# A change to a kernel

A Trainium2 kernel in raw Bass. Each change is traced through the code before it is run; then its result is given, and at the end why.

## The inputs

From the reference program:

~~~python
kernel_name = 'mk_seq_postln_d1_jaxref_r8_70a0e4'
~~~

The reference program's inputs, by name, type and shape:

~~~text
L0_attn_states: float32 [8, 256, 128]
L0_attn_Wq: float32 [128, 1024]
L0_attn_bq: float32 [1024]
L0_attn_Wk: float32 [128, 1024]
L0_attn_bk: float32 [1024]
L0_attn_Wv: float32 [128, 1024]
L0_attn_bv: float32 [1024]
L0_attn_Wo: float32 [1024, 128]
L0_attn_bo: float32 [128]
L0_ffn_centroids: float32 [8, 128]
L0_ffn_ln_g: float32 [8, 128]
L0_ffn_ln_b: float32 [8, 128]
L0_ffn_w1: float32 [8, 512, 128]
L0_ffn_b1: float32 [8, 512]
L0_ffn_w2: float32 [8, 128, 512]
L0_ffn_b2: float32 [8, 128]
~~~

## The kernel

This version passes the check below. Parts that the changes do not touch are left out, as marked.

~~~python
import math
from contextlib import ExitStack
import concourse.bass as bass
from concourse import mybir
from concourse.alu_op_type import AluOpType as ALU
ACT = mybir.ActivationFunctionType
AX = mybir.AxisListType
F32 = mybir.dt.float32
F32R = mybir.dt.float32r
BF16 = mybir.dt.bfloat16
F16 = mybir.dt.float16
I32 = mybir.dt.int32
U32 = mybir.dt.uint32
P = 128
EPS = 1e-5
BLOCK_TILES = 4
BLOCK = BLOCK_TILES * P
# ... lines 18 to 24 left out
def value_units(k):
    if k < 0:
        return (0, 1)
    if k < 5:
        return ((2, 3), (4,), (5,), (6,), (7, 8))[k]
    return (k + 4,)
def bank_plan(groups):
    last = groups // 8 - 1
    plan = [("q", 0), ("k", 0)] + [("v", m) for m in value_units(-1)]
    for k in range(groups):
# ... lines 35 to 38 left out
        plan += [("v", m) for m in value_units(k) if m < groups]
# ... lines 40 to 51 left out
WORK_BANKS = 2
# ... lines 53 to 55 left out
def attention_moe(nc, x, Wq, bq, Wk, bk, Wv, bv, Wo, bo, cen, ln_g, ln_b, w1, b1, w2, b2, out):
    B, S, D = x.shape
    HD = Wq.shape[1]
# ... lines 59 to 61 left out
    C = HD // P
    BLOCKS = N // BLOCK
# ... lines 64 to 66 left out
    WBC = F + FK + 2
    SLOTS = E * N + PAD_TILES * P
    assert (S, D, DH * 2, C, BLOCK) == (2 * P, P, P, 8, 2 * S)
    slots = nc.dram_tensor("slots", [SLOTS, ROW], F32, kind="Internal").ap()
    x_rows = x.rearrange("b s d -> (b s) d")
    out_rows = out.rearrange("b s d -> (b s) d")
    with ExitStack() as ctx:
        def sb(name, shape, dt=F32):
            return ctx.enter_context(nc.sbuf_tensor(name, shape, dt))
        def sem(name):
            return ctx.enter_context(nc.semaphore(name))
        ps_scores = ctx.enter_context(nc.psum_tensor("ps_scores", [P, 3, 512], F32))
        ps_ctx = ctx.enter_context(nc.psum_tensor("ps_ctx", [P, 2, 512], F32))
        ps_work = ctx.enter_context(nc.psum_tensor("ps_work", [P, WORK_BANKS, 512], F32))
        ps_proj = ctx.enter_context(nc.psum_tensor("ps_proj", [P, 512], F32))
        EX = BLOCK_TILES * DV
        beside = ps_ctx[:, :, EX:EX + P]
        beside_aff = ps_ctx[:, 0, EX + P:EX + P + BLOCK_TILES * E]
        beside_rank = ps_ctx[:, 1, EX + P:EX + P + BLOCK_TILES * E]
        ps_down = [ps_scores[:, 2, 0:D], ps_proj[:, 0:D]]
# ... lines 87 to 93 stand in the diff
        upto = sb("upto", [P, E, E])
        tile_ids = sb("tile_ids", [P, TILES])
# ... lines 96 to 102 stand in the diff
        xT_lo = sb("xT_lo", [P, 2, BLOCK], F32R)
        w_hi = [sb(f"w_hi{n}", [P, HD], F32R) for n in range(4)]
        w_lo = [sb(f"w_lo{n}", [P, HD], F32R) for n in range(4)]
        w2T = sb("w2T", [P, E * F])
        qT, kT, v32 = (w2T[:, n * 2 * BLOCK:(n + 1) * 2 * BLOCK].rearrange("p (a c) -> p a c", a=2) for n in range(3))
        v_hi = sb("v_hi", [P, BLOCK_TILES, 2 * C, DV], F16)
        v_lo = sb("v_lo", [P, BLOCK_TILES, 2 * C, DH], F16)
        p_hi = sb("p_hi", [P, 2, 3 * BLOCK], F16)
        p_lo = sb("p_lo", [P, 2, 3 * BLOCK], F16)
        log_factor = sb("log_factor", [P, 1])
        probs = sb("probs", [P, 2, 3 * BLOCK])
        rden = sb("rden", [P, 2, BLOCK_TILES, 1])
        ctxn = sb("ctxn", [P, 2, BLOCK_TILES, 2, DH])
# ... lines 116 to 122 stand in the diff
        squares = sb("squares", [P, 2, BLOCK_TILES, 1])
        roots = sb("roots", [P, 2, BLOCK_TILES, 1])
        rvar = sb("rvar", [P, BLOCK_TILES, 1])
        inner = sb("inner", [P, BLOCK_TILES, 1])
        minus_half = sb("minus_half", [P, 2, BLOCK_TILES, 1])
        ones32 = sb("ones32", [P, P])
        gate = sb("gate", [P, BLOCK_TILES, 1])
        both = sb("both", [P, BLOCK_TILES, 1])
        pay = sb("pay", [P, BLOCK_TILES, ROW])
        pay_last = sb("pay_last", [P, BLOCK_TILES, ROW])
        yT = sb("yT", [P, 2, BLOCK])
        cenT = sb("cenT", [P, E])
        aff = sb("aff", [P, BLOCK_TILES, E])
        top = sb("top", [P, BLOCK_TILES, 1])
        best = sb("best", [P, BLOCK_TILES, E])
        best_id = sb("best_id", [P, BLOCK_TILES, E])
        first = sb("first", [P, BLOCK_TILES, 1])
        exp_neg = sb("exp_neg", [P, BLOCK_TILES, 1])
        exp_one = sb("exp_one", [P, BLOCK_TILES, 1])
        chosen = sb("chosen", [P, BLOCK_TILES, E], BF16)
# ... lines 143 to 152 left out
        stage = wb[:, 0:4 * HD]
# ... lines 154 to 170 left out
            return free[side][:, at:taken[side]].rearrange("p (a d) -> p a d", a=parts)
        wst = over_weights(0, RING, WBC)
        xx = over_weights(0, RING, D)
        fin = over_weights(0, RING, D)
        xg = over_weights(1, LOADS, ROW)
        hin = over_weights(1, 2, P)
        hT = over_weights(1, 2, FK * P)
        fy = over_weights(1, 2, D)
        fz = over_weights(1, 2, D)
        sd3 = sb("sd3", [P, 2, 1])
        st3 = sb("st3", [P, 2, 6])
        mv3 = sb("mv3", [P, 2, 2])
        rs3 = sb("rs3", [P, 2, 1])
        eps = sb("eps", [P, 1])
        consts_ready = sem("consts_ready")
        memset_done = sem("memset_done")
        ident_ready = sem("ident_ready")
        w_hi_ready = [[sem(f"w_hi_ready{n}_{h}") for h in range(2)] for n in range(3)]
        wout_hi_ready = sem("wout_hi_ready")
        x_loaded = [sem(f"x_loaded{n}") for n in range(2)]
# ... lines 191 to 198 stand in the diff
        first_x_turned = sem("first_x_turned")
        small_ready = sem("small_ready")
        slots_filled = sem("slots_filled")
# ... lines 202 to 208 stand in the diff
        work_filled = [sem(f"work_filled{b}") for b in range(WORK_BANKS)]
        work_drained = [sem(f"work_drained{b}") for b in range(WORK_BANKS)]
        scores_ready = sem("scores_ready")
        head_scored = sem("head_scored")
        exp_done = sem("exp_done")
        probs_masked = sem("probs_masked")
# ... lines 215 to 220 stand in the diff
        xT_split = sem("xT_split")
        yT_ready = sem("yT_ready")
        xsum_ready = sem("xsum_ready")
        aff_taken = sem("aff_taken")
        pay_ready = sem("pay_ready")
        cT_hi_ready = sem("cT_hi_ready")
        proj_filled = sem("proj_filled")
        proj_drained = sem("proj_drained")
        var_ready = sem("var_ready")
        rstd_ready = sem("rstd_ready")
        mvout_ready = sem("mvout_ready")
        sdout_ready = sem("sdout_ready")
        top_ready = sem("top_ready")
        expneg_ready = sem("expneg_ready")
        chosen_ready = sem("chosen_ready")
        seen_ready = sem("seen_ready")
        slot_ready = sem("slot_ready")
        scatter_begun = sem("scatter_begun")
        scattered = sem("scattered")
        turned = sem("turned")
# ... lines 241 to 256 left out
        GROUPS = 8 * BLOCKS
        plan = bank_plan(GROUPS)
        slots_of = slot_plan(BLOCKS)
        slots_before = [sum(len(v) for at, v in slots_of.items() if at < k) for k in range(GROUPS + 1)]
        place_in_plan = {what: at for at, what in enumerate(plan)}
        def work(kind, n):
            at = place_in_plan[(kind, n)]
            return at % WORK_BANKS, at // WORK_BANKS + 1
        def wait(eng, s, value):
            if value > 0:
                eng.wait_ge(s, value)
        def table_row(n, engine, most, tiles=TILES):
            _, values = nc.values_load_multi_w_load_instructions(
                table[0:1, n, 0:tiles], engines=(engine,), min_val=0, max_val=most,
                skip_runtime_bounds_check_because="the table's values are clamped to the experts' and slots' ranges")
            return values
        BQ, BK, BO, B1, LG, LB, CEN = 0, C, 2 * C, 2 * C + 1, 2 * C + 1 + E * FK, 2 * C + 1 + E * FK + E, 2 * C + 1 + E * FK + 2 * E
        SMALL = CEN + E
        N_SMALL = 5
        HALF = HD // 2
        block = ctx.enter_context(nc.Block())
        @block.sync
        def _(sp):
            x_tiles = x_rows.rearrange("(t p) d -> p t d", p=P)
            sp.dma_start(x_all[:, 0:BLOCK_TILES, :], x_tiles[:, 0:BLOCK_TILES, :]).then_inc(x_loaded[0], 16)
            for h in range(2):
                if h == 1:
                    sp.wait_ge(memset_done, 1)
                    for row, n, src in ((BO, 1, bo.rearrange("(c p) -> c p", p=P)), (B1, E * FK, b1.rearrange("e (k p) -> (e k) p", p=P)),
                                        (LG, E, ln_g), (LB, E, ln_b), (CEN, E, cen)):
                        sp.dma_start(small_rows[row:row + n, :], src).then_inc(small_loaded, 16)
# ... lines 288 to 295 stand in the diff
            sp.wait_ge(exp_done, 2)
            sp.dma_start(w1n[:].rearrange("p (e k) d -> p e k d", e=E),
                         w1.rearrange("e (k p) d -> p e k d", p=P)).then_inc(wffn_loaded, 16)
            sp.dma_start(w2n[:], w2.rearrange("e d f -> d e f")).then_inc(wffn_loaded, 16)
            sp.dma_start(b2_all[:].rearrange("p e d -> p (e d)"),
                         b2.rearrange("e d -> (e d)").partition_broadcast(P)).then_inc(wffn_loaded, 16)
            sp.wait_ge(consts_ready, 1)
            tiles = SLOTS // P
            per = tiles // 4
            view = slots.rearrange("(n p) c -> p n c", p=P)
            for n in range(4):
                sp.dma_start(view[:, n * per:(n + 1) * per, :],
                             fill[:].unsqueeze(1).broadcast_to([P, per, ROW])).then_inc(slots_filled, 16)
            sp.wait_ge(table_ready, 1)
            experts = table_row(0, mybir.EngineType.SP, E - 1)
            def load_weights(j):
                if j >= RING:
                    sp.wait_ge(hT_ready, FK * (j - RING + 1))
                sp.dma_start(wst[:, j % RING, :], wb[:, bass.ds(experts[j] * WBC, WBC)]).then_inc(wst_loaded[j % RING], 16)
            def load_rows(j):
                if j >= LOADS:
                    sp.wait_ge(stored[j % LOADS], 16 * (j // LOADS))
                sp.dma_start(xg[:, j % LOADS, :], slots[bass.ds(rows[j], P), :]).then_inc(slots_loaded[j % LOADS], 16)
            sp.wait_ge(turn_drained, 2 * E)
            load_weights(0)
            load_weights(1)
            rows = table_row(1, mybir.EngineType.SP, SLOTS - P)
            sp.wait_ge(scattered, 16 * BLOCKS * BLOCK_TILES)
            for j in range(2, TILES):
                load_weights(j)
                if j + 2 < TILES:
                    load_rows(j + 2)
        @block.gpsimd
        def _(pool):
            count = [0]
            def link(ins):
                count[0] += 1
                ins.then_inc(pool_step, 1)
                pool.wait_ge(pool_step, count[0])
            pool.memset(small_rows[:], 0.0).then_inc(memset_done, 1)
# ... lines 336 to 342 stand in the diff
            link(pool.memset(ones[:], 1.0))
            link(pool.affine_select(out=before[:], in_=ones[:], compare_op=ALU.is_gt, fill=0.0, base=0,
                                    pattern=[[1, P]], channel_multiplier=-1))
            pool.iota(region[:], pattern=[[N, E]], base=0, channel_multiplier=0, allow_small_or_imprecise_dtypes=True)
            pool.iota(ids_below[:], pattern=[[1, E]], base=-E, channel_multiplier=0, allow_small_or_imprecise_dtypes=True)
            pool.iota(thresholds[:], pattern=[[P, 16]], base=0, channel_multiplier=0, allow_small_or_imprecise_dtypes=True)
            pool.iota(tile_ids[:], pattern=[[1, TILES]], base=0, channel_multiplier=0, allow_small_or_imprecise_dtypes=True)
            pool.iota(token_f[:], pattern=[[P, BLOCK_TILES]], base=0, channel_multiplier=1, allow_small_or_imprecise_dtypes=True)
            link(pool.memset(upto[:], 1.0))
            link(pool.affine_select(out=upto[:], in_=upto[:], compare_op=ALU.is_ge, fill=0.0, base=0,
                                    pattern=[[1, E], [-1, E]], channel_multiplier=0))
            link(pool.memset(v_hi[:, :, :, DH:DV], VALUE_FACTOR))
            link(pool.memset(log_factor[:], math.log(PROB_FACTOR)))
            link(pool.memset(pay[:], 0.0))
            link(pool.memset(pay_last[:], 0.0))
# ... lines 358 to 364 stand in the diff
                    pool.wait_ge(exp_done, 2 * g + part + 1)
                    v = probs[:, par, start:end].rearrange("p (n q) -> p n q", q=step)[:, :, 0:P]
                    pool.affine_select(out=v, in_=v, compare_op=ALU.is_ge, fill=0.0, base=0,
                                       pattern=[[0, 4], [1, P]], channel_multiplier=-1).then_inc(probs_masked, 1)
            def root(b):
                pool.wait_ge(var_ready, b + 1)
                pool.tensor_tensor(roots[:], squares[:], minus_half[:], ALU.pow).then_inc(rstd_ready, 1)
            def sum_xT(b):
                wait(pool, aff_taken, b - 1)
                pool.wait_ge(xT_split, 2 * (b + 1))
                pool.tensor_tensor(yT[:, b % 2, :], xT_hi[:, b % 2, :].bitcast(F32), xT_lo[:, b % 2, :].bitcast(F32),
                                   ALU.add).then_inc(xsum_ready, 1)
            def add_attn(b):
                pool.wait_ge(xsum_ready, b + 1)
                pool.wait_ge(proj_drained, b + 1)
                pool.tensor_tensor(yT[:, b % 2, :], yT[:, b % 2, :], aT[:], ALU.add).then_inc(yT_ready, 1)
            def scatter(b, t):
                if b == 0 and t == 0:
                    pool.wait_ge(slots_filled, 64)
                pool.wait_ge(slot_ready, b + 1)
# ... lines 385 to 388 left out
            for k in range(GROUPS):
# ... lines 390 to 399 left out
            for t in range(BLOCK_TILES):
                scatter(BLOCKS - 2, t)
            root(BLOCKS - 1)
            for t in range(BLOCK_TILES):
                scatter(BLOCKS - 1, t)
                if t == 2:
                    pool.nop().then_inc(scatter_begun, 1)
            for j in range(TILES):
                pool.wait_ge(fin_ready, j + 1)
                pool.indirect_dma_start(out_rows, bass.IndirectOffsetOnAxis(
                    ap=xg.bitcast(U32)[:, j % LOADS, TOKEN:TOKEN + 1], axis=0), fin[:, j % RING, :], None,
                    bounds_check=N - 1, oob_is_err=False).then_inc(stored[j % LOADS], 16)
            for q in range(LOADS):
                pool.wait_ge(stored[q], 16 * len(range(q, TILES, LOADS)))
        @block.scalar
        def _(act):
            def tanh_qk(g):
                for kind, dst, base in (("q", qT, BQ), ("k", kT, BK)):
                    b, n = work(kind, g)
                    act.wait_ge(work_filled[b], n)
# ... lines 420 to 429 stand in the diff
                for cols in (slice(0, 2 * BLOCK), slice(2 * BLOCK, 3 * BLOCK)):
                    act.activation(probs[:, g % 2, cols], ps[:, cols], ACT.Exp, scale=DH ** -0.5,
                                   bias=log_factor[:]).then_inc(exp_done, 1)
            def high_probs(g):
                for part, cols in enumerate((slice(0, 2 * BLOCK), slice(2 * BLOCK, 3 * BLOCK))):
                    act.wait_ge(probs_masked, 2 * g + part + 1)
                    act.copy(p_hi[:, g % 2, cols], probs[:, g % 2, cols]).then_inc(p_hi_ready, 1)
            def high_ctx(g):
                b, n = work("ctxT", g)
                act.wait_ge(work_filled[b], n)
                act.copy(cT_hi[:, g % 2, :], ps_work[:, b, :]).then_inc(cT_hi_ready, 1)
            def tanh_out(b):
                act.wait_ge(proj_filled, b + 1)
                act.activation(aT[:], ps_proj[:], ACT.Tanh, bias=small[:, BO:BO + 1]).then_inc(proj_drained, 1)
            def exp_gate(blk):
                act.wait_ge(top_ready, blk + 1)
                act.activation(exp_neg[:], gate[:], ACT.Exp, scale=-1.0).then_inc(expneg_ready, 1)
            def high_weights(n, h):
                at = n * HD + h * HALF
                act.wait_ge(wqkv_loaded[n][h], 16)
                act.copy(w_hi[n][:, h * HALF:(h + 1) * HALF], stage[:, at:at + HALF]).then_inc(w_hi_ready[n][h], 1)
# ... lines 451 to 462 left out
            act.wait_ge(consts_ready, 2)
            for m in value_units(-1):
# ... lines 465 to 469 left out
            for k in range(GROUPS):
# ... lines 471 to 474 left out
                if k + 1 < GROUPS:
                    tanh_qk(k + 1)
                if k == GROUPS - 1:
# ... lines 478 to 480 left out
                if k < GROUPS - 1:
# ... lines 482 to 484 left out
                for m in value_units(k):
                    if m < GROUPS:
                        tanh_v(m)
                if k == 0:
                    act.wait_ge(wout_loaded, 16)
                    act.copy(w_hi[3][:], stage[:, 3 * HD:4 * HD]).then_inc(wout_hi_ready, 1)
            high_ctx(GROUPS - 2)
# ... lines 492 to 498 left out
            high_ctx(GROUPS - 1)
# ... lines 500 to 520 left out
                        xg[:, j % LOADS, BACK:BACK + 1]).then_inc(twice_ready, 1)
            def deviation(j):
                act.wait_ge(mvout_ready, j + 1)
                act.activation(sd3[:, j % 2, :], mv3[:, j % 2, 1:2], ACT.Sqrt, bias=eps[:]).then_inc(sdout_ready, 1)
            for j in range(TILES + 3):
                if j < TILES:
                    relu(j)
                    twice(j)
                if 2 <= j < TILES + 2:
                    deviation(j - 2)
        @block.vector
        def _(dve):
            links = [0]
            def link(ins):
                links[0] += 1
                ins.then_inc(dve_step, 1)
                dve.wait_ge(dve_step, links[0])
            def low_weights(n, h):
                at = n * HD + h * HALF
                dve.wait_ge(w_hi_ready[n][h], 1)
# ... lines 541 to 551 stand in the diff
            def split_first_xT():
                dve.wait_ge(first_x_turned, 1)
                split_xT(0, ps_proj[:], slice(0, BLOCK)).then_inc(xT_split, 2)
            def split_xT_beside(blk, h):
                src = beside
                wait(dve, xsum_ready, blk - 1)
                hi, lo = (w[:, blk % 2, h * 2 * P:(h + 1) * 2 * P].rearrange("p (a c) -> p a c", a=2)
                          for w in (xT_hi, xT_lo))
                link(dve.tensor_copy(hi, src))
                dve.tensor_tensor(lo, src, hi, ALU.subtract).then_inc(beside_drained, 1)
                dve.sem_inc(xT_split, 1)
            def normalise(g):
                dve.wait_ge(ctx_ready, g + 1)
                c = ps_ctx[:, :, 0:BLOCK_TILES * DV].rearrange("p h (t e) -> p h t e", e=DV)
                link(dve.reciprocal(rden[:], c[:, :, :, DH:DV]))
                dve.tensor_tensor(ctxn[:, g % 2].rearrange("p t h d -> p h t d"), c[:, :, :, 0:DH],
                                  rden[:].broadcast_to([P, 2, BLOCK_TILES, DH]), ALU.mult).then_inc(ctx_normed, 1)
            def low_probs(g, part):
                cols = (slice(0, 2 * BLOCK), slice(2 * BLOCK, 3 * BLOCK))[part]
                dve.wait_ge(p_hi_ready, 2 * g + part + 1)
# ... lines 572 to 580 stand in the diff
                                         op0=ALU.mult, op1=ALU.subtract).then_inc(v_split, 1)
            def low_ctx(g):
                b, n = work("ctxT", g)
                dve.wait_ge(cT_hi_ready, g + 1)
                dve.tensor_tensor(cT_lo[:, g % 2, :], ps_work[:, b, :], cT_hi[:, g % 2, :],
                                  ALU.subtract).then_inc(work_drained[b], 1)
            def stats_of(tiles):
                for t in tiles:
                    last = dve.bn_stats(stats[:, t, :], y[:, t, :])
                return last
            def moments():
                for t in range(BLOCK_TILES):
                    last = dve.bn_aggr(mv[:, t, :], stats[:, t, :])
                link(last)
                var = mv[:, :, 1:2]
                link(dve.tensor_scalar(squares[:, 0], var, EPS, None, ALU.add))
                dve.reciprocal(rvar[:], squares[:, 0])
                link(dve.scalar_tensor_tensor(out=inner[:], in0=squares[:, 0], scalar=EPS, in1=var, op0=ALU.mult,
                                              op1=ALU.add))
                dve.tensor_tensor(squares[:, 1], inner[:], rvar[:], ALU.mult).then_inc(var_ready, 1)
            def residual_beside(blk, h):
                at = blk * BLOCK_TILES + 2 * h
                link(dve.tensor_tensor(y[:, 2 * h:2 * h + 2, :], beside, x_all[:, at:at + 2, :], ALU.add))
                dve.sem_inc(beside_drained, 1)
# ... lines 605 to 607 left out
            def last_residual():
                blk = BLOCKS - 1
                b, n = work("attn", blk)
                dve.wait_ge(work_filled[b], n)
                dve.tensor_tensor(y[:].rearrange("p t d -> p (t d)"), ps_work[:, b, :],
                                  x_all[:, blk * BLOCK_TILES:(blk + 1) * BLOCK_TILES, :].rearrange("p t d -> p (t d)"),
                                  ALU.add).then_inc(work_drained[b], 1)
                dve.wait_ge(work_drained[b], n)
            def layer_norm_1(blk):
                dve.wait_ge(rstd_ready, blk + 1)
                wait(dve, scattered, 16 * BLOCK_TILES * blk)
# ... lines 619 to 621 left out
            def normed_rows(tiles, rows=pay):
                for t in tiles:
                    last = dve.tensor_scalar(rows[:, t, 0:D], y[:, t, :], mv[:, t, 0:1], both[:, t, :],
                                             ALU.subtract, ALU.mult)
# ... lines 626 to 629 left out
            def centre_centroids():
                dve.scalar_tensor_tensor(out=cenT[:], in0=beside_aff[:, 0:E], scalar=-1.0 / D, in1=cenT[:],
                                         op0=ALU.mult, op1=ALU.add).then_inc(beside_drained, 1)
            def take_aff_beside(blk):
                link(dve.tensor_copy(aff[:], beside_aff.rearrange("p (t e) -> p t e", e=E)))
                dve.sem_inc(beside_drained, 1)
                dve.sem_inc(aff_taken, 1)
# ... lines 637 to 646 left out
            def last_choice():
                b, n = work("aff", BLOCKS - 1)
                dve.wait_ge(work_filled[b], n)
                src = ps_work[:, b, 0:BLOCK_TILES * E].rearrange("p (t e) -> p t e", e=E)
                link(dve.tensor_reduce(top[:], src, AX.X, ALU.max))
                link(dve.tensor_tensor(best[:], src, top[:].broadcast_to([P, BLOCK_TILES, E]), ALU.is_ge))
                dve.sem_inc(work_drained[b], 1)
# ... lines 654 to 657 left out
            def add_region(src):
                link(dve.tensor_tensor(slot8[:], src.rearrange("p (t e) -> p t e", e=E),
                                       region[:].unsqueeze(1).broadcast_to([P, BLOCK_TILES, E]), ALU.add))
            def take_ranks_beside(blk):
                add_region(beside_rank)
                dve.sem_inc(beside_drained, 1)
            def take_ranks(blk):
                b, n = work("rank", blk)
                dve.wait_ge(work_filled[b], n)
                add_region(ps_work[:, b, 0:BLOCK_TILES * E])
                dve.sem_inc(work_drained[b], 1)
            def place(blk):
                dve.wait_ge(expneg_ready, blk + 1)
                link(dve.tensor_scalar(exp_one[:], exp_neg[:], 1.0, None, ALU.add))
                dve.reciprocal(pay[:, :, ALPHA:ALPHA + 1], exp_one[:])
                dve.tensor_copy(pay[:].bitcast(I32)[:, :, TOKEN:TOKEN + 1], token_f[:]).then_inc(pay_ready, 1)
                dve.tensor_scalar(token_f[:], token_f[:], float(BLOCK), None, ALU.add)
            def place_slots(blk):
                link(dve.tensor_tensor(slot8c[:], slot8[:], chosen[:], ALU.mult))
                link(dve.tensor_reduce(slot_f[:], slot8c[:], AX.X, ALU.add))
                dve.tensor_copy(slot_i[:, blk % 2, :].unsqueeze(2), slot_f[:]).then_inc(slot_ready, 1)
                if blk < BLOCKS - 1:
                    link(dve.tensor_reduce(block_sum[:], chosen[:].rearrange("p t e -> p e t"), AX.X, ALU.add))
                    dve.tensor_tensor(seen[:].unsqueeze(2), seen[:].unsqueeze(2), block_sum[:], ALU.add).then_inc(seen_ready, 1)
# ... lines 682 to 696 stand in the diff
            dve.memset(seen[:], 0.0).then_inc(seen_ready, 1)
            def drain_beside(k):
                for kind, b, h in slots_of.get(k, ()):
                    if kind == "xT":
                        split_xT_beside(b, h)
                    elif kind == "attn":
                        residual_beside(b, h)
                    elif kind == "csum":
                        centre_centroids()
                    elif kind == "aff":
                        take_aff_beside(b)
                    else:
                        take_ranks_beside(b)
            dve.wait_ge(x_loaded[1], 16)
            for k in range(GROUPS):
                i, s = k % 8, k // 8
                if k >= 1:
                    normalise(k - 1)
# ... lines 715 to 727 stand in the diff
                if s >= 1 and i == 4:
                    layer_norm_1(s - 1)
                if s >= 1 and i == 5:
                    choose(s - 1)
                    scale_gate(s - 1)
                if 1 <= s < BLOCKS - 1 and i == 7:
                    place(s - 1)
                    place_slots(s - 1)
            low_ctx(GROUPS - 2)
            normalise(GROUPS - 1)
            place(BLOCKS - 2)
            place_slots(BLOCKS - 2)
            low_ctx(GROUPS - 1)
            wbv = wb[:].rearrange("p (e c) -> p e c", e=E)
            dve.tensor_copy(wbv[:, :, F:F + FK], small[:, B1:B1 + E * FK].rearrange("p (e k) -> p e k", e=E))
            dve.tensor_copy(wbv[:, :, F + FK:F + FK + 1], small[:, LG:LG + E].unsqueeze(2))
            dve.tensor_copy(wbv[:, :, F + FK + 1:F + FK + 2], small[:, LB:LB + E].unsqueeze(2))
            dve.tensor_copy(pay_last[:].bitcast(I32)[:, :, TOKEN:TOKEN + 1], token_f[:])
            dve.wait_ge(xsum_ready, BLOCKS)
            dve.wait_ge(proj_drained, BLOCKS)
            dve.tensor_tensor(yT[:, (BLOCKS - 1) % 2, :], yT[:, (BLOCKS - 1) % 2, :], aT[:], ALU.add).then_inc(yT_ready, 1)
# ... lines 749 to 759 left out
            link(dve.tensor_scalar(exp_one[:], exp_neg[:], 1.0, None, ALU.add))
            dve.reciprocal(pay_last[:, :, ALPHA:ALPHA + 1], exp_one[:]).then_inc(pay_ready, 1)
            normed_rows((2, 3), pay_last).then_inc(pay_ready, 1)
            b, n = work("count", 0)
            dve.wait_ge(work_filled[b], n)
            link(dve.tensor_copy(n_e[:], ps_work[:, b, 0:E]))
            link(dve.tensor_tensor(over[:], n_e[:].unsqueeze(2).broadcast_to([P, E, 16]),
                                   thresholds[:].unsqueeze(1).broadcast_to([P, E, 16]), ALU.is_gt))
            link(dve.tensor_reduce(tiles_e[:].unsqueeze(2), over[:], AX.X, ALU.add))
            dve.tensor_scalar(jump[:], tiles_e[:], -float(P), float(N), ALU.mult, ALU.add)
            link(dve.tensor_tensor(ends8[:], upto[:], tiles_e[:].unsqueeze(1).broadcast_to([P, E, E]), ALU.mult))
            link(dve.tensor_reduce(ends[:].unsqueeze(2), ends8[:], AX.X, ALU.add))
# ... lines 772 to 775 left out
            dve.tensor_reduce(exp_of[:].unsqueeze(2), past[:], AX.X, ALU.add)
            link(dve.tensor_reduce(skipped[:].unsqueeze(2), past_t[:], AX.X, ALU.add))
            dve.tensor_scalar(table[:, 0, 0:TILES], exp_of[:], float(E - 1), None, ALU.min)
            link(dve.tensor_tensor(table[:, 1, 0:TILES], row_of[:], skipped[:], ALU.add))
            dve.sem_inc(table_ready, 1)
            def scale_in(j):
# ... lines 782 to 784 left out
                dve.tensor_scalar(hin[:, p, :], ps_work[:, p, 0:P], w[:, F + FK:F + FK + 1],
                                  w[:, F + FK + 1:F + FK + 2], ALU.mult, ALU.add).then_inc(hin_ready, 1)
            dve.wait_ge(table_ready, 1)
            experts = table_row(0, mybir.EngineType.DVE, E - 1)
            def add_b2(j):
                e = experts[j]
                dve.wait_ge(f_filled, j + 1)
                dve.tensor_tensor(fy[:, j % 2, :], ps_down[j % 2],
                                  b2_all[:].rearrange("p e d -> p (e d)")[:, bass.ds(e * D, D)],
                                  ALU.add).then_inc(f_drained, 1)
            def residual(j):
                dve.wait_ge(f_drained, j + 1)
                dve.wait_ge(twice_ready, j + 1)
                dve.scalar_tensor_tensor(out=fz[:, j % 2, :], in0=fy[:, j % 2, :],
                                         scalar=xg[:, j % LOADS, ALPHA:ALPHA + 1], in1=xx[:, j % RING, :],
                                         op0=ALU.mult, op1=ALU.add).then_inc(fz_ready, 1)
# ... lines 801 to 809 left out
            def norm_out(j):
# ... lines 811 to 814 left out
                dve.tensor_scalar(fin[:, j % RING, :], fz[:, p, :], mv3[:, p, 0:1], rs3[:, p, :], ALU.subtract,
# ... lines 816 to 822 left out
        def _(pe):
            def fill_work(kind, n):
                b, n = work(kind, n)
                wait(pe, work_drained[b], n - 1)
                return b
            def drained(kind, n):
                b, n = work(kind, n)
                pe.wait_ge(work_drained[b], n)
            def transposes(b, tiles):
                for t in range(BLOCK_TILES):
                    last = pe.transpose(ps_work[:, b, t * P:(t + 1) * P], tiles[t], ident[:])
                last.then_inc(work_filled[b], 1)
            def product3(o, lhs, rhs, start=True, stop=True):
                pe.matmul(o, lhs[0], rhs[0], start=start, stop=False)
                pe.matmul(o, lhs[0], rhs[1], start=False, stop=False)
                return pe.matmul(o, lhs[1], rhs[0], start=False, stop=stop)
            def turn_first_x():
                pe.wait_ge(x_loaded[0], 16)
                for t in range(BLOCK_TILES):
                    last = pe.transpose(ps_proj[:, t * P:(t + 1) * P], x_all[:, t, :], ident[:])
                last.then_inc(first_x_turned, 1)
            def project_qk(g):
                blk, i = g // 8, g % 8
                if i == 0:
                    pe.wait_ge(xT_split, 2 * (blk + 1))
                for w, kind in enumerate(("q", "k")):
                    if g in (0, 4):
                        pe.wait_ge((wq_split, wk_split)[w], 1 + g // 4)
                    b = fill_work(kind, g)
                    cols = slice(i * P, (i + 1) * P)
                    product3(ps_work[:, b, :], (w_hi[w][:, cols], w_lo[w][:, cols]),
                             (xT_hi[:, blk % 2, :], xT_lo[:, blk % 2, :])).then_inc(work_filled[b], 1)
            def project_v(m):
# ... lines 856 to 871 stand in the diff
                def second_tile(hh, bb):
                    rows, o, at = slice(hh * DH, (hh + 1) * DH), bb * S + P, hh * S + bb * P
                    return pe.matmul(ps_scores[:, 2, at:at + P], kT[rows, par, o:o + P], qT[rows, par, o:o + P],
                                     start=True, stop=True)
                def first_tiles(hh, bb):
                    rows, o = slice(hh * DH, (hh + 1) * DH), bb * S
                    return pe.matmul(ps_scores[:, hh, o:o + S], kT[rows, par, o:o + P], qT[rows, par, o:o + S],
                                     start=True, stop=True)
                second_tile(0, 0)
                first_tiles(1, 0)
                second_tile(0, 1).then_inc(head_scored, 1)
                first_tiles(1, 1)
                first_tiles(0, 0)
                pe.wait_ge(head_scored, g + 1)
                second_tile(1, 0)
                first_tiles(0, 1)
                second_tile(1, 1).then_inc(scores_ready, 1)
            def contexts(g):
                pair, par = g % 8, g % 2
                if pair % 4 == 0:
                    pe.wait_ge(v_split, g // 4 * 4 + 4)
                pe.wait_ge(probs_ready, 2 * (g + 1))
                wait(pe, beside_drained, slots_before[g + 1])
                wait(pe, ctx_normed, g)
                for bb in range(2):
                    for hh in range(2):
                        h = 2 * pair + hh
                        first, second = hh * BLOCK + bb * S, 2 * BLOCK + hh * S + bb * P
                        for qt, kt, at in ((0, 0, first), (1, 0, first + P), (1, 1, second)):
                            cols, tok = slice(at, at + P), 2 * bb + kt
                            o = ps_ctx[:, hh, (2 * bb + qt) * DV:(2 * bb + qt + 1) * DV]
                            pe.matmul(o, p_hi[:, par, cols], v_hi[:, tok, h, :], start=(kt == 0), stop=False)
                            pe.matmul(o[:, 0:DH], p_hi[:, par, cols], v_lo[:, tok, h, :], start=False, stop=False)
                            last = pe.matmul(o, p_lo[:, par, cols], v_hi[:, tok, h, :], start=False,
# ... lines 906 to 913 left out
            def project_out(g):
                blk, c = g // 8, g % 8
                if g == 0:
                    pe.wait_ge(wout_split, 1)
                if c == 0:
                    wait(pe, proj_drained, blk)
                drained("ctxT", g)
                cols = slice(c * P, (c + 1) * P)
                last = product3(ps_proj[:], (w_hi[3][:, cols], w_lo[3][:, cols]),
                                (cT_hi[:, g % 2, :], cT_lo[:, g % 2, :]), start=(c == 0), stop=(c == C - 1))
                if c == C - 1:
                    last.then_inc(proj_filled, 1)
# ... lines 926 to 961 left out
            def last_affinities(blk):
                pe.wait_ge(yT_ready, blk + 1)
                b = fill_work("aff", blk)
                affinities(blk, ps_work[:, b, 0:BLOCK_TILES * E]).then_inc(work_filled[b], 1)
            def last_ranks(blk):
                pe.wait_ge(chosen_ready, blk + 1)
                pe.wait_ge(seen_ready, blk + 1)
                b = fill_work("rank", blk)
                ranks(ps_work[:, b, 0:BLOCK_TILES * E]).then_inc(work_filled[b], 1)
            pe.wait_ge(ident_ready, 1)
            for n in range(WARM_MATMULS):
                pe.matmul(ps_scores[:, 0, 0:P], ident[:], ident[:], start=True, stop=True)
            turn_first_x()
            pe.wait_ge(qk_bias_loaded, 32)
            pe.transpose(ps_ctx[:, 0, 0:2 * C], small_rows[0:2 * C, :], ident[0:2 * C, 0:2 * C]).then_inc(small_turned, 1)
            for n in range(KEEP_WARM):
                pe.matmul(ps_scores[:, 0, 0:P], ident[:], ident[:], start=True, stop=True)
            project_qk(0)
            for m in value_units(-1):
                project_v(m)
            pe.wait_ge(small_loaded, 16 * N_SMALL)
            pe.transpose(ps_ctx[:, 1, 0:P], small_rows[:], ident[:]).then_inc(small_turned, 1)
# ... lines 984 to 991 stand in the diff
                    if k == 1:
                        pe.wait_ge(small_ready, 2)
# ... lines 994 to 999 stand in the diff
            def turn_weights(n):
                pe.wait_ge(exp_done, 2 * GROUPS)
                if n >= 3:
                    pe.wait_ge(turn_drained, n - 2)
                for k in range(FK):
                    src = w1n[:, n * FK + k, :] if n < E else w2n[:, n - E, k * P:(k + 1) * P]
                    last = pe.transpose(ps_scores[:, n % 3, k * P:(k + 1) * P], src, ident[:])
                last.then_inc(turned, 1)
            turn_ctx(GROUPS - 2)
            pe.wait_ge(wffn_loaded, 48)
            for n in range(0, 3):
                turn_weights(n)
            contexts(GROUPS - 1)
            project_out(GROUPS - 3)
            turn_ctx(GROUPS - 1)
            project_out(GROUPS - 2)
            turn_weights(3)
            project_out(GROUPS - 1)
            for n in range(4, 6):
# ... lines 1019 to 1026 left out
            pe.matmul(ps_work[:, b, 0:E], ones[:], seen[:], start=True, stop=False)
            for t in range(BLOCK_TILES):
                last = pe.matmul(ps_work[:, b, 0:E], ones[:], chosen[:, t, :], start=False, stop=(t == BLOCK_TILES - 1))
            last.then_inc(work_filled[b], 1)
# ... lines 1031 to 1037 left out
            def turn_n(j):
# ... lines 1039 to 1041 left out
                pe.transpose(ps_work[:, j % 2, 0:P], xg[:, j % LOADS, 0:D], ident[:]).then_inc(nT_filled, 1)
# ... lines 1043 to 1092 left out
~~~

## The check

Each version is built for the chip and then run in the instruction-level simulator with its race detector on. The run must end, and the outputs must be finite and agree with the reference within bounds. A version can fail by a data race, a semaphore race, a deadlock, NaN or inf, wrong values, a read of memory that it has not written, or a refusal by the build. The simulator fills memory that was never written with NaN and refuses most reads of bytes that still belong to an earlier tile.

## Change 1, to the kernel above

~~~diff
--- before.py
+++ after.py
@@ -87,7 +87,6 @@
         ident = sb("ident", [P, P])
         before = sb("before", [P, P], BF16)
         ones = sb("ones", [P, P], BF16)
-        ones_rows = sb("ones_rows", [P, P], F32R)
         region = sb("region", [P, E])
         ids_below = sb("ids_below", [P, E])
         thresholds = sb("thresholds", [P, 16])
@@ -96,7 +95,8 @@
         fill = sb("fill", [P, ROW])
         small_rows = sb("small_rows", [P, P])
         small = sb("small", [P, P])
-        bv_parts = sb("bv_parts", [P, HD], F32R)
+        bv_all = sb("bv_all", [P, HD])
+        v_sum = sb("v_sum", [P, 512])
         b2_all = sb("b2_all", [P, E, D])
         x_all = sb("x_all", [P, N // P, D])
         xT_hi = sb("xT_hi", [P, 2, BLOCK], F32R)
@@ -116,7 +116,6 @@
         cT_hi = sb("cT_hi", [P, 2, BLOCK], F32R)
         cT_lo = sb("cT_lo", [P, 2, BLOCK], F32R)
         aT = sb("aT", [P, BLOCK])
-        bv_row = sb("bv_row", [1, HD])
         y = sb("y", [P, BLOCK_TILES, D])
         stats = sb("stats", [P, BLOCK_TILES, 6])
         mv = sb("mv", [P, BLOCK_TILES, 2])
@@ -191,8 +190,7 @@
         wqkv_loaded = [[sem(f"wqkv_loaded{n}_{h}") for h in range(2)] for n in range(3)]
         wout_loaded = sem("wout_loaded")
         qk_bias_loaded = sem("qk_bias_loaded")
-        bv_loaded = sem("bv_loaded")
-        bv_cleared = sem("bv_cleared")
+        bv_loaded = [sem(f"bv_loaded{n}") for n in range(2)]
         small_loaded = sem("small_loaded")
         wffn_loaded = sem("wffn_loaded")
         small_turned = sem("small_turned")
@@ -202,7 +200,7 @@
         wq_split = sem("wq_split")
         wk_split = sem("wk_split")
         wv_split = sem("wv_split")
-        bv_split = sem("bv_split")
+        v_biased = sem("v_biased")
         wout_split = sem("wout_split")
         pool_step = sem("pool_step")
         dve_step = sem("dve_step")
@@ -215,6 +213,7 @@
         p_hi_ready = sem("p_hi_ready")
         probs_ready = sem("probs_ready")
         v_split = sem("v_split")
+        v_tanh = sem("v_tanh")
         ctx_ready = sem("ctx_ready")
         ctx_normed = sem("ctx_normed")
         beside_drained = sem("beside_drained")
@@ -288,8 +287,8 @@
                 for n, w in enumerate((Wq, Wk, Wv)):
                     at = n * HD + h * HALF
                     sp.dma_start(stage[:, at:at + HALF], w[:, h * HALF:(h + 1) * HALF]).then_inc(wqkv_loaded[n][h], 16)
-                    if h == 0 and n == 1:
-                        sp.dma_start(bv_row[:], bv.rearrange("(o n) -> o n", o=1)).then_inc(bv_loaded, 16)
+                sp.dma_start(bv_all[:, h * HALF:(h + 1) * HALF],
+                             bv[h * HALF:(h + 1) * HALF].partition_broadcast(P)).then_inc(bv_loaded[h], 16)
             sp.dma_start(stage[:, 3 * HD:4 * HD].rearrange("p (c d) -> p c d", c=C),
                          Wo.rearrange("(c p) d -> p c d", p=P)).then_inc(wout_loaded, 16)
             sp.dma_start(x_all[:, BLOCK_TILES:, :], x_tiles[:, BLOCK_TILES:, :]).then_inc(x_loaded[1], 16)
@@ -336,7 +335,6 @@
             link(pool.memset(ident[:], 0.0))
             pool.affine_select(out=ident[:], in_=ident[:], compare_op=ALU.not_equal, fill=1.0, base=0,
                                pattern=[[-1, P]], channel_multiplier=1).then_inc(ident_ready, 1)
-            pool.memset(bv_parts[:].bitcast(F32), 0.0).then_inc(bv_cleared, 1)
             link(pool.memset(fill[:], 0.0))
             link(pool.iota(fill[:].bitcast(I32)[:, TOKEN:TOKEN + 1], pattern=[[0, 1]], base=N, channel_multiplier=1))
             pool.nop().then_inc(consts_ready, 1)
@@ -358,7 +356,6 @@
             link(pool.memset(minus_half[:], -0.5))
             link(pool.memset(ones32[:], 1.0))
             link(pool.memset(eps[:], EPS))
-            link(pool.memset(ones_rows[:].bitcast(F32), 1.0))
             pool.nop().then_inc(consts_ready, 1)
             def mask(g, par):
                 for part, (start, end, step) in enumerate(((0, 2 * BLOCK, S), (2 * BLOCK, 3 * BLOCK, P))):
@@ -420,10 +417,9 @@
                     act.activation(dst[:, g % 2, :], ps_work[:, b, :], ACT.Tanh,
                                    bias=small[:, base + g % 8:base + g % 8 + 1]).then_inc(work_drained[b], 1)
             def tanh_v(m):
-                b, n = work("v", m)
-                act.wait_ge(work_filled[b], n)
+                act.wait_ge(v_biased, m + 1)
                 wait(act, v_split, m - 1)
-                act.activation(v32[:, m % 2, :], ps_work[:, b, :], ACT.Tanh).then_inc(work_drained[b], 1)
+                act.activation(v32[:, m % 2, :], v_sum[:], ACT.Tanh).then_inc(v_tanh, 1)
             def exp_scores(g):
                 act.wait_ge(scores_ready, g + 1)
                 ps = ps_scores[:].rearrange("p b c -> p (b c)")
@@ -541,11 +537,16 @@
                 dve.tensor_tensor(w_lo[n][:, h * HALF:(h + 1) * HALF], stage[:, at:at + HALF],
                                   w_hi[n][:, h * HALF:(h + 1) * HALF],
                                   ALU.subtract).then_inc((wq_split, wk_split, wv_split)[n], 1)
-            def split_bv(h):
-                cols = slice(h * HALF, (h + 1) * HALF)
-                link(dve.tensor_copy(bv_parts[0:1, cols], bv_row[:, cols]))
-                dve.tensor_tensor(bv_parts[32:33, cols], bv_row[:, cols], bv_parts[0:1, cols],
-                                  ALU.subtract).then_inc(bv_split, 1)
+            def add_bv(m):
+                b, n = work("v", m)
+                half = m % 8 // 4
+                if m in (0, 4):
+                    dve.wait_ge(bv_loaded[half], 16)
+                dve.wait_ge(work_filled[b], n)
+                wait(dve, v_tanh, m)
+                dve.tensor_tensor(v_sum[:], ps_work[:, b, :], bv_all[:, half * 512:(half + 1) * 512],
+                                  ALU.add).then_inc(work_drained[b], 1)
+                dve.sem_inc(v_biased, 1)
             def split_xT(blk, src, cols):
                 link(dve.tensor_copy(xT_hi[:, blk % 2, cols], src))
                 return dve.tensor_tensor(xT_lo[:, blk % 2, cols], src, xT_hi[:, blk % 2, cols], ALU.subtract)
@@ -572,9 +573,8 @@
                 dve.tensor_tensor(p_lo[:, g % 2, cols], probs[:, g % 2, cols], p_hi[:, g % 2, cols],
                                   ALU.subtract).then_inc(probs_ready, 1)
             def split_v(m):
-                b, n = work("v", m)
                 t, heads = m % 4, slice(m % 8 // 4 * C, (m % 8 // 4 + 1) * C)
-                dve.wait_ge(work_drained[b], n)
+                dve.wait_ge(v_tanh, m + 1)
                 src, hi = v32[:, m % 2, :].rearrange("p (h d) -> p h d", d=DH), v_hi[:, t, heads, 0:DH]
                 link(dve.tensor_scalar(hi, src, VALUE_FACTOR, None, ALU.mult))
                 dve.scalar_tensor_tensor(out=v_lo[:, t, heads, :], in0=src, scalar=VALUE_FACTOR, in1=hi,
@@ -682,15 +682,13 @@
             split_first_xT()
             low_weights(0, 0)
             low_weights(1, 0)
-            dve.wait_ge(bv_cleared, 1)
-            dve.wait_ge(bv_loaded, 16)
-            split_bv(0)
             low_weights(2, 0)
+            add_bv(0)
             low_weights(0, 1)
+            add_bv(1)
             low_weights(1, 1)
             for m in value_units(-1):
                 split_v(m)
-            split_bv(1)
             low_weights(2, 1)
             dve.wait_ge(small_ready, 2)
             dve.tensor_copy(cenT[:], small[:, CEN:CEN + E])
@@ -715,13 +713,19 @@
                     drain_beside(k)
                 if 2 <= k < GROUPS - 1:
                     low_ctx(k - 2)
+                if k >= 6:
+                    for m in value_units(k - 1):
+                        if m < GROUPS:
+                            split_v(m)
                 low_probs(k, 0)
                 low_probs(k, 1)
                 if k == GROUPS - 1:
                     low_ctx(k - 2)
                 for m in value_units(k):
                     if m < GROUPS:
-                        split_v(m)
+                        add_bv(m)
+                        if k < 5:
+                            split_v(m)
                 if k == 0:
                     dve.wait_ge(wout_hi_ready, 1)
                     dve.tensor_tensor(w_lo[3][:], stage[:, 3 * HD:4 * HD], w_hi[3][:], ALU.subtract).then_inc(wout_split, 1)
@@ -856,16 +860,12 @@
                 blk, t, half = m // 8, m % 4, m % 8 // 4
                 if m in (0, 4):
                     pe.wait_ge(wv_split, 1 + half)
-                    pe.wait_ge(bv_split, 1 + half)
-                if m == 0:
-                    pe.wait_ge(consts_ready, 2)
                 if m % 8 == 0:
                     pe.wait_ge(xT_split, 2 * (blk + 1))
                 b = fill_work("v", m)
                 toks, cols = slice(t * P, (t + 1) * P), slice(half * 512, (half + 1) * 512)
-                pe.matmul(ps_work[:, b, :], ones_rows[:], bv_parts[:, cols], start=True, stop=False)
                 product3(ps_work[:, b, :], (xT_hi[:, blk % 2, toks], xT_lo[:, blk % 2, toks]),
-                         (w_hi[2][:, cols], w_lo[2][:, cols]), start=False).then_inc(work_filled[b], 1)
+                         (w_hi[2][:, cols], w_lo[2][:, cols])).then_inc(work_filled[b], 1)
             def scores(g):
                 drained("k", g)
                 par = g % 2
@@ -984,8 +984,6 @@
             for k in range(GROUPS):
                 i, s = k % 8, k // 8
                 scores(k)
-                if k >= 3:
-                    project_out(k - 3)
                 if k + 1 < GROUPS:
                     project_qk(k + 1)
                 if k >= 1:
@@ -994,6 +992,8 @@
                     contexts(k - 1)
                 if k >= 2:
                     turn_ctx(k - 2)
+                if k >= 3:
+                    project_out(k - 3)
                 for m in value_units(k):
                     if m < GROUPS:
                         project_v(m)
~~~

### Trace

1. The hunks, in order.
 - `ones_rows`, `bv_parts` and `bv_row` go; `bv_all` [P, HD] and `v_sum` [P, 512] come, both F32.
 - `bv_loaded` becomes two semaphores, `bv_cleared` and `bv_split` go, and `v_biased` and `v_tanh` come.
 - SP loads each half of `bv` by partition broadcast.
 - Pool loses the memsets of `bv_parts` and `ones_rows`.
 - ACT `tanh_v` reads `v_sum` after `v_biased`, and increments `v_tanh`.
 - DVE gets `add_bv`, which drains the PSUM bank; `split_v` waits on `v_tanh`.
 - The DVE prologue interleaves `add_bv(0)` and `add_bv(1)`. In the loop `split_v` comes one trip late from unit 9 on.
 - PE drops the ones matmul and its waits on `bv_split` and `consts_ready`; `project_out(k - 3)` moves after `turn_ctx(k - 2)`.

2. Space and shapes. HD is 1024. Removed per partition are 512 + 4096 + 4096 = 8704 bytes; added are 4096 + 2048 = 6144 bytes. SBUF use shrinks. `add_bv` reads one PSUM operand and one SBUF operand, both [128, 512], and writes SBUF F32. VectorE may take one PSUM tensor input, so this is legal.

3. Does the first matmul still open the group? `product3(...)` now uses its default `start=True`, then two accumulating matmuls, the last with `stop=True`. The bank is written whole, and the bias is added later. The sum matches the old one within rounding.

4. Is the bias written before its first read? The SP loop gives `bv_loaded[0]` and `bv_loaded[1]` 16 each. `add_bv` waits at m=0 (half 0) and m=4 (half 1). For m=8..11 half is 0 and for m=12 half is 1, both already loaded. Each has its own semaphore, so DMA completion order does not matter.

5. Which waits went with the removed PE block? `consts_ready` 2 also covered the Pool memset of `v_hi[:, :, :, DH:DV]`, read by `contexts`. The remaining chain is `act.wait_ge(consts_ready, 2)` before the first `tanh_v`, `v_tanh` into `split_v`, and `v_split` 4 before `contexts(0)`. That chain orders it. `bv_cleared` protected only a removed buffer. The next Pool memset, of `fill`, is still linked.

6. Bank counts. The old drain of a v unit was one ACT increment of `work_drained[b]`; the new one is one DVE increment after `work_filled[b]` reaches n. Each v entry of the plan still yields exactly one increment, and the next fill of the bank waits for it. No count shifts.

7. Late `split_v`. Unit 9 is added at k=5 and split at k=6; unit 11 is added at k=7 and split at k=8. `contexts(8)` waits for `v_split` 12 and is issued in PE trip 9, after DVE trip 8 can supply it. Unit 12 overwrites the half read by contexts 4..7 and is split at k=9, behind `normalise(8)`. The last unit, GROUPS-1, is added at k=GROUPS-5 and split at GROUPS-4. Every unit is split once.

8. Reuse of `v32` and `v_sum`. `tanh_v(10)` waits for `v_split` 9, so unit 8 has left slot 0. `add_bv(m)` waits for `v_tanh` m, so the ACT read of unit m-1 has ended before `v_sum` is overwritten. The write-after-read direction is closed.

9. Moved `project_out`. `high_ctx(g)` writes `cT_hi[:, g % 2]`, last read by `project_out(g - 2)` in PE trip g+1; `turn_ctx(g)` is issued in trip g+2. MATMULs complete in program order, so `work_filled` of `turn_ctx(g)` implies the reads are over. At the tail, `project_out(GROUPS - 3)` still precedes `turn_ctx(GROUPS - 1)`.

10. Could the move close a cycle? `project_out(7)` in trip 10 now follows `contexts(9)` and `turn_ctx(8)`. A cycle could come from an attention slot inside trip 10, or from `tanh_out` ahead of `tanh_qk(11)` on ACT. Those lines are left out, so nothing is concluded.

11. Prologue. `add_bv(0)` follows `low_weights(2, 0)`, which PE needs through `wv_split` 1. `add_bv(1)` needs `v_tanh` 1, from `tanh_v(0)`, which needs only `v_biased` 1, constants and the ACT lines before it. ACT's placing of the second weight halves is left out, so its order against `tanh_v(1)` stays open.

12. Is `v_sum` written when ACT reads it? The producer is `dve.tensor_tensor(v_sum[:], ...).then_inc(work_drained[b], 1)`, followed by `dve.sem_inc(v_biased, 1)`. ACT executes `act.wait_ge(v_biased, m + 1)` and then reads `v_sum[:]`. It has no wait on `work_drained[b]` for this unit. The completion increment therefore goes to PE's semaphore, and ACT is released by a separate semaphore instruction. The Trainium skill (PSUM page) says semaphore operations are sequencer instructions, for which earlier engine work need only be dispatched, and that the increment must sit on the producer or behind a drain. Nothing between the two lines waits for `work_drained[b]` or `dve_step`.

13. Compare `split_xT_beside`, which also has an unlinked `dve.sem_inc(xT_split, 1)`. There PE has a second path: v unit 8 reuses the bank that a later `low_ctx` drains on completion, after that split. Elsewhere `take_aff_beside`, `take_ranks_beside` and the table code put `link(...)` before `sem_inc`. For `v_sum` at m=0, by contrast, the add is the last DVE operation before the increment and no later completion is awaited by ACT. A 512-element fp32 add from PSUM takes hundreds of nanoseconds, so ACT can start inside it.

14. Weighing. Banks, counts, buffer reuse, bias loading and the removed constant wait all close. Two possible cycles depend on lines left out. The access without a printed completion edge is ACT's read of `v_sum`, from the first unit on. The forecast is a data race on `v_sum` between the DVE write and the ACT read; the remaining doubt is whether `sem_inc` is issued as something that waits for the engine.

Verdict before the run: it fails with a data race (chance of passing: 42 in 100).

### Result

The version failed with a data race.

~~~text
RaceCondition: Single-core race (core 0)
READ(v_sum) without proper synchronization with prior op WRITE(v_sum) which is DVE instruction #6, but this READ is only synchronized with DVE instructions through #5.
Prior Instruction I-1680 : DVE TensorTensor wait:S[work_filled0]>=2 out=[dt.float32@v_sum_set:[[512, 128], [1, 512]]] in=[dt.float32@ps_work_set:[[1024, 128], [1, 512]], dt.float32@bv_all_set:[[1024, 128], [1, 512]]] op=AluOpType.add  update:S[work_drained0]++1
Current Instruction I-867 : ACT Activation wait:S[v_biased]>=1 out=[dt.float32@w2T_set+2048:[[4096, 128], [1, 512]]] in=[dt.float32@v_sum_set:[[512, 128], [1, 512]], 0, 1, 0] func=ActivationFunctionType.Tanh  update:S[v_tanh]++1
~~~

## Trying a fix

Step 12 found it: DVE #6 is `add_bv(0)`'s write of `v_sum`; ACT I-867, released by `v_biased`>=1, is ordered only through #5. The increment must follow completion, as `last_residual` does. `split_xT_beside` has the same slip before `xT_split` (step 13), so it gets `link`.

~~~diff
--- before.py
+++ after.py
@@ -547,4 +547,5 @@
                 dve.tensor_tensor(v_sum[:], ps_work[:, b, :], bv_all[:, half * 512:(half + 1) * 512],
                                   ALU.add).then_inc(work_drained[b], 1)
+                dve.wait_ge(work_drained[b], n)
                 dve.sem_inc(v_biased, 1)
             def split_xT(blk, src, cols):
@@ -560,5 +561,6 @@
                           for w in (xT_hi, xT_lo))
                 link(dve.tensor_copy(hi, src))
-                dve.tensor_tensor(lo, src, hi, ALU.subtract).then_inc(beside_drained, 1)
+                link(dve.tensor_tensor(lo, src, hi, ALU.subtract))
+                dve.sem_inc(beside_drained, 1)
                 dve.sem_inc(xT_split, 1)
             def normalise(g):
~~~

ACT is now released only after the add has completed; the PE's refill of the bank waits for the same n, so no later increment can race with the new wait. Both added waits await the DVE's own preceding instruction, and every count and the space total stay unchanged, so they add no cycle. The remaining risk is a fault hidden behind this early race: the moved `project_out` or the prologue order against left-out ACT lines may deadlock. Chance of passing: 76 in 100.

The patched version passed the check.

The run confirms that `tanh_v` now follows the completed add and that no second fault was hidden; the patched version was not run on a chip. The wait cures the fault and gives up the DVE issuing anything behind the add before it completes. `tanh_v` could instead wait for `work_drained[b]` at n. The hunk in `split_xT_beside` was not tested alone, so its need is not proven. The try says that every count stays unchanged, but the added `link` raises `dve_step` once more per call; `links[0]` follows it, so the later waits stay matched.

## Why change 1 failed

The deciding rule is on the Trainium skill's PSUM page: a trailing sequencer instruction waits for dispatch of earlier engine work, not for its completion. The increment is safe on the producing instruction or on a drain, or behind a wait for the producer's own completion increment, as in the patch. Before the change ACT read the bank itself after `act.wait_ge(work_filled[b], n)`, which the PE's last matmul raised on completion. A chip would be exposed too, by that page's rule.

The trace in hindsight. Step 12 decided it, and step 13 found no later completion that ACT awaits. The result settles the doubt in step 14: the checker does not treat `sem_inc` as waiting for the engine. The patched version keeps the moved `project_out`, the prologue order and the wait of `add_bv(1)` on `v_tanh` 1, and its run ends, so the possible cycles of steps 10 and 11 do not close. The starting kernel passed with the unlinked `sem_inc(xT_split, 1)` of step 13.

To carry over. When a buffer is handed to another engine through a separate `sem_inc`, check that the issuing engine waits for the producer's completion or drains before that increment, or that the reader is ordered after that completion by another path, such as a wait on the producer's own semaphore.
